# Value projection of the first attention: PSUM bank use and its bias-add evacuation

A Trainium2 kernel in raw Bass for eight cores, reviewed for correctness before it was run.

## The reference

~~~python
import numpy as np
import jax
import jax.numpy as jnp
def _softmax(x, axis=-1):
    return jax.nn.softmax(x, axis=axis)
def _gelu(x):
    return jax.nn.gelu(x, approximate=True)
def _silu(x):
    return jax.nn.silu(x)
def _sigmoid(x):
    return jax.nn.sigmoid(x)
def _layernorm(x, axis=-1, eps=1e-5):
    m = jnp.mean(x, axis=axis, keepdims=True)
    v = jnp.var(x, axis=axis, keepdims=True)
    return (x - m) / jnp.sqrt(v + eps)
def _scatter_add(tgt, idx, src, axis=0):
    return tgt.at[idx].add(src)
def _segment_sum(src, seg, n):
    return jax.ops.segment_sum(src, seg, n)
kernel_name = 'mk_seq_postln_d1_jaxref_2048_37e4fd'
def setup_inputs(seed: int = 0):
    np.random.seed(seed)
    _w = jnp.asarray
    def _L0_attn_setup():
        import jax, jax.numpy as jnp
        import numpy as np
        D_MODEL = 2048
        HEADS = 16
        HEAD_DIM = D_MODEL // HEADS
        key = jax.random.key(seed)
        k1, k2, k3 = jax.random.split(key, 3)
        B, S = (1, 2048)
        x = jax.random.normal(k1, (B, S, D_MODEL), dtype=jnp.float32)
        Wqkv_w = jax.random.normal(k2, (D_MODEL + 2 * HEAD_DIM, D_MODEL), dtype=jnp.float32) * D_MODEL ** (-0.5)
        Wqkv_b = jnp.zeros((D_MODEL + 2 * HEAD_DIM,), dtype=jnp.float32)
        out_w = jax.random.normal(k3, (D_MODEL, D_MODEL), dtype=jnp.float32) * D_MODEL ** (-0.5)
        out_b = jnp.zeros((D_MODEL,), dtype=jnp.float32)
        return {'x': x, 'Wqkv_w': Wqkv_w, 'Wqkv_b': Wqkv_b, 'out_w': out_w, 'out_b': out_b}
    _L0_attn_in = _L0_attn_setup()
    def _L0_ffn_setup():
        import jax, jax.numpy as jnp
        import numpy as np
        N_HEAD = 16
        N_EMBD = 2048
        R = 8
        HEAD_DIM = N_EMBD // N_HEAD
        D_STD = HEAD_DIM - R
        THRESHOLD = 0.1
        B, T = (4, 1024)
        key = jax.random.key(seed)
        k1, k2, k3, k4, k5 = jax.random.split(key, 5)
        fused_dim = 2 * N_HEAD * D_STD + N_EMBD + 2 * N_HEAD * R
        x = jax.random.normal(k1, (B, T, N_EMBD), dtype=jnp.float32)
        Wa = jax.random.normal(k2, (N_EMBD, fused_dim), dtype=jnp.float32) * 0.02
        Wp = jax.random.normal(k3, (N_EMBD, N_EMBD), dtype=jnp.float32) * 0.02
        w_std = jax.random.uniform(k4, (N_HEAD,), dtype=jnp.float32, minval=0.3, maxval=0.7)
        w_rec = jax.random.uniform(k5, (N_HEAD,), dtype=jnp.float32)
        return {'x': x, 'Wa': Wa, 'Wp': Wp, 'w_std': w_std, 'w_rec': w_rec}
    _L0_ffn_in = _L0_ffn_setup()
    _d = {
        "L0_attn_x": _L0_attn_in["x"],
        "L0_attn_Wqkv_w": _L0_attn_in["Wqkv_w"],
        "L0_attn_Wqkv_b": _L0_attn_in["Wqkv_b"],
        "L0_attn_out_w": _L0_attn_in["out_w"],
        "L0_attn_out_b": _L0_attn_in["out_b"],
        "L0_ffn_Wa": _L0_ffn_in["Wa"],
        "L0_ffn_Wp": _L0_ffn_in["Wp"],
        "L0_ffn_w_std": _L0_ffn_in["w_std"],
        "L0_ffn_w_rec": _L0_ffn_in["w_rec"],
    }
    _x0 = _d["L0_attn_x"]
    _d["L0_attn_x"] = jax.random.normal(jax.random.fold_in(jax.random.key(seed), 1), (8, 2048, 2048), dtype=_x0.dtype)
    del _x0
    return _d
def reference(L0_attn_x, L0_attn_Wqkv_w, L0_attn_Wqkv_b, L0_attn_out_w, L0_attn_out_b, L0_ffn_Wa, L0_ffn_Wp, L0_ffn_w_std, L0_ffn_w_rec):
    def _L0_attn_ref(x, Wqkv_w, Wqkv_b, out_w, out_b):
        import jax, jax.numpy as jnp
        import numpy as np
        D_MODEL = 2048
        HEADS = 16
        HEAD_DIM = D_MODEL // HEADS
        B, S, _ = x.shape
        qkv = jnp.einsum('bsd,ed->bse', x, Wqkv_w) + Wqkv_b
        q = qkv[..., :D_MODEL]
        k = qkv[..., D_MODEL:D_MODEL + HEAD_DIM]
        v = qkv[..., D_MODEL + HEAD_DIM:]
        q = q.reshape(B, S, HEADS, HEAD_DIM)
        scale = 1.0 / np.sqrt(HEAD_DIM)
        scores = jnp.einsum('bqhd,bkd->bhqk', q, k) * scale
        min_val = jnp.finfo(scores.dtype).min
        causal = jnp.tril(jnp.ones((S, S), dtype=bool))
        scores = jnp.where(causal[None, None], scores, min_val)
        attn = jax.nn.softmax(scores, axis=-1)
        ctx = jnp.einsum('bhqk,bkd->bqhd', attn, v)
        ctx = ctx.reshape(B, S, D_MODEL)
        out = jnp.einsum('bsd,ed->bse', ctx, out_w) + out_b
        return out
    def _L0_ffn_ref(x, Wa, Wp, w_std, w_rec):
        import jax, jax.numpy as jnp
        import numpy as np
        N_HEAD = 16
        N_EMBD = 2048
        R = 8
        HEAD_DIM = N_EMBD // N_HEAD
        D_STD = HEAD_DIM - R
        THRESHOLD = 0.1
        B, T = (4, 1024)
        Bx, Tx, C = x.shape
        H, D, Ds, r = (N_HEAD, HEAD_DIM, D_STD, R)
        s_std = jnp.sqrt(jnp.clip(w_std, 1e-08, None))
        s_rec = jnp.sqrt(jnp.clip(w_rec, 1e-08, None))
        col_scale = jnp.concatenate([jnp.repeat(s_std, Ds), jnp.repeat(s_std, Ds), jnp.ones((C,), dtype=x.dtype), jnp.repeat(s_rec, r), jnp.repeat(s_rec, r)])
        Wb = Wa * col_scale[None, :]
        fused = x @ Wb
        q_std_end = H * Ds
        k_std_end = q_std_end + H * Ds
        v_end = k_std_end + C
        q_low_end = v_end + H * r
        def heads(t, d):
            return t.reshape(Bx, Tx, H, d).transpose(0, 2, 1, 3)
        Q_std = heads(fused[..., :q_std_end], Ds)
        K_std = heads(fused[..., q_std_end:k_std_end], Ds)
        V = heads(fused[..., k_std_end:v_end], D)
        Q_low = heads(fused[..., v_end:q_low_end], r)
        K_low = heads(fused[..., q_low_end:], r)
        use_ra = (w_rec > THRESHOLD)[None, :, None, None]
        q_tail = jnp.where(use_ra, K_low, Q_low)
        k_tail = jnp.where(use_ra, Q_low, K_low)
        Qf = jnp.concatenate([Q_std, q_tail], axis=-1)
        Kf = jnp.concatenate([K_std, k_tail], axis=-1)
        scale = 1.0 / jnp.sqrt(jnp.asarray(D, dtype=x.dtype))
        scores = jnp.einsum('bhtd,bhsd->bhts', Qf, Kf) * scale
        causal = jnp.tril(jnp.ones((Tx, Tx), dtype=bool))
        scores = jnp.where(causal[None, None], scores, jnp.finfo(scores.dtype).min)
        attn = jax.nn.softmax(scores, axis=-1)
        out = jnp.einsum('bhts,bhsd->bhtd', attn, V)
        y = out.transpose(0, 2, 1, 3).reshape(Bx, Tx, C)
        return y @ Wp
    x = L0_attn_x
    x = _layernorm(x + _L0_attn_ref(x, L0_attn_Wqkv_w, L0_attn_Wqkv_b, L0_attn_out_w, L0_attn_out_b), axis=-1)
    x = _layernorm(x + _L0_ffn_ref(x, L0_ffn_Wa, L0_ffn_Wp, L0_ffn_w_std, L0_ffn_w_rec), axis=-1)
    return x
~~~

## The kernel before

This version failed with a data race:

~~~text
PsumBankConflict: PSUM bank conflict (core 0): DVE READ(pj1) and the earlier PE WRITE(pj1) both use PSUM bank 5, partitions 0-31, and nothing orders them: the earlier instruction is PE instruction #55 and engine DVE is only synchronized with PE instructions through #32. Two engines may not access one 2048-byte PSUM bank within the same 32-partition quadrant at the same time, reads included and whether or not their bytes overlap (here partitions 0-127 on PE and 0-127 on DVE): the bank is one single-ported RAM per partition and the hardware does not arbitrate. On trn2 the NEFF runs to completion and NRT reports TRAINIUM_NC_ERROR_TYPE_PSUM_COLLISION (NRT_EXEC_COMPLETED_WITH_ERR, code 1004), a colliding read can return corrupted data and a colliding Activation or DVE write is mostly dropped; measured for every pairing of a PE write, an Activation read or write and a DVE read or write in one block, clean across quadrants and across banks. Order the two with a semaphore wait, or put them on different banks. (neuron-cc's scheduler fences such pairs, in a pass concourse does not run; Tile serializes the accesses to each PSUM bank.)
Prior Instruction I-205 :  PE Matmult out=[dt.float32@pj1_set+256:[[512, 128], [1, 128]]] in=[dt.bfloat16@wv1_78_set+768:[[2048, 128], [1, 128]], dt.bfloat16@bufB_73_set+12544:[[32768, 128], [1, 128]]] start_tensor_calc=False stop_tensor_calc=False tile_size=(128, 128) tile_position=(0, 0) 
[cut]
~~~

Parts that the change does not touch are left out, as marked.

~~~python
import math
import contextlib
from collections import deque
import numpy as np
import concourse.bass as bass
import concourse.mybir as mybir
from concourse.bass_utils import run_bass_kernel_spmd
F32 = mybir.dt.float32
BF16 = mybir.dt.bfloat16
AF = mybir.ActivationFunctionType
ALU = mybir.AluOpType
AX = mybir.AxisListType
S = 2048
D = 2048
H = 16
NCH = D // 128
NJ = S // 128
NW = S // 512
ISQ = 1.0 / math.sqrt(128.0)
EPS = 1e-5
ENGINES = ("tensor", "vector", "scalar", "gpsimd", "sync")
CONST0 = 16928
# ... lines 23 to 27 left out
class Prog:
# ... lines 29 to 35 left out
    def do(self, eng, fn, waits=(), inc=None, inc_by=1):
# ... lines 37 to 50 left out
        return tokv
    def pe(self, fn, waits=(), inc=True):
        return self.do("tensor", fn, waits=waits, inc="mm" if inc else None)
    def ve(self, fn, waits=()):
        return self.do("vector", fn, waits=waits, inc="ve")
# ... lines 56 to 63 left out
    def emit(self):
        nc = self.nc
        with contextlib.ExitStack() as es:
            handles = {n: es.enter_context(nc.semaphore(n)) for n in self.counts}
# ... lines 68 to 91 left out
STEPS = head_steps()
NST = len(STEPS)
WIN_END = [max(i for i, s in enumerate(STEPS) if s[0] == w) for w in range(NW)]
WIN_BEG = [min(i for i, s in enumerate(STEPS) if s[0] == w) for w in range(NW)]
# ... lines 96 to 101 left out
def build_program():
    nc = bass.Bass("TRN2", target_bir_lowering=False)
    x_d = nc.dram_tensor("x", [S, D], F32, kind="ExternalInput")
    xT_d = nc.dram_tensor("xT", [NW, 128, NCH, 512], F32, kind="ExternalInput")
    wq_d = nc.dram_tensor("wq", [18, 128, NCH * 128], F32, kind="ExternalInput")
    bqk_d = nc.dram_tensor("bqk", [128, 18], F32, kind="ExternalInput")
    bv_d = nc.dram_tensor("bv", [128, 128], F32, kind="ExternalInput")
    wo_d = nc.dram_tensor("wo", [4, 128, H * 512], F32, kind="ExternalInput")
    bo_d = nc.dram_tensor("bo", [128, D], F32, kind="ExternalInput")
    wqk_d = nc.dram_tensor("wqk", [H, 2, 128, NCH * 128], F32, kind="ExternalInput")
    wv_d = nc.dram_tensor("wv", [H // 2, 128, NCH * 256], F32, kind="ExternalInput")
    wp_d = nc.dram_tensor("wp", [4, 128, H * 512], F32, kind="ExternalInput")
    csel_d = nc.dram_tensor("csel", [128, H], F32, kind="ExternalInput")
    wrec_d = nc.dram_tensor("wrecb", [128, H], F32, kind="ExternalInput")
    out_d = nc.dram_tensor("out", [S, D], F32, kind="ExternalOutput")
    x2_d = nc.dram_tensor("x2_res", [S, D], F32, kind="Internal")
    rr_d = nc.dram_tensor("rr_res", [2 * H, NW, 512], F32, kind="Internal")
    mx_d = nc.dram_tensor("mx_res", [2 * H, 128], F32, kind="Internal")
    P = Prog(nc)
# ... lines 121 to 132 left out
    bqs = const("bqs", [128, H], F32)
    bv = const("bv_sb", [128, 128], F32)
    strip = const("strip", [128, 224], BF16)
    csel = const("csel_sb", [128, H], F32)
# ... lines 137 to 159 left out
    kT = row("kT", 0, S, BF16)
    v1 = row("v1", 4096, S, BF16)
    q1 = [row(f"q1_{i}", 8192 + 4096 * i, S, BF16) for i in range(2)]
    pt1 = [row(f"pt1_{i}", 16384 + 2048 * i, 1024, BF16) for i in range(4)]
# ... lines 164 to 185 left out
    def ps(name, cols):
        return root.enter_context(nc.psum_tensor(name, [128, cols], F32))
    s_ps = [ps("s_ps0", 1024), ps("s_ps1", 1024)]
    pj = [ps("pj0", 512), ps("pj1", 512)]
    c_ps = ps("c_ps", 512)
    l_ps = ps("l_ps", 512)
    banks = [pj[0][:, :], pj[1][:, :], s_ps[0][:, 0:512], s_ps[0][:, 512:1024],
             s_ps[1][:, 0:512], s_ps[1][:, 512:1024], c_ps[:, :], l_ps[:, :]]
    bank_free = [None] * 8
    pj_free = [None, None]
    pj_turn = [0]
    def next_pj():
        b = pj_turn[0] % 2
        pj_turn[0] += 1
        return b
    tok_small = [P.dma("sync", "ini0", bqk[:, :], bqk_d[:, :]),
                 P.dma("sync", "ini1", bv[:, :], bv_d[:, :])]
    tok_cs = P.dma("sync", "ini2", csel[:, :], csel_d[:, :])
    tok_wr = P.dma("sync", "ini3", wrecb[:, :], wrec_d[:, :])
    xT3 = bufB[:, :].rearrange("p (c s) -> p c s", c=NCH)
    tok_x = {}
    def load_x(w, parts):
        n = NCH // parts
        for i in range(parts):
            t = P.dma("gpsimd", f"xt{w}_{i}", xT3[:, i * n:(i + 1) * n, w * 512:(w + 1) * 512],
                      xT_d[w, :, i * n:(i + 1) * n, :])
            for c in range(i * n, (i + 1) * n):
                tok_x[(w, c)] = t
    tok_wk = P.dma("gpsimd", "lwk", wk1[:, :], wq_d[16, :, :])
    load_x(0, 4)
    tok_wv = P.dma("gpsimd", "lwv", wv1[:, :], wq_d[17, :, :])
    ws_tok = [None] * 3
    ws_tok[0] = P.dma("gpsimd", "ws0", ws[0][:, :], wq_d[0, :, :])
# ... lines 219 to 224 left out
    tok_strip = P.ve(lambda v: v.memset(strip[:, 96:128], 1.0), waits=[t0])
    tok_bqs = P.ve(lambda v: v.tensor_scalar_mul(bqs[:, :], bqk[:, 0:H], ISQ), waits=tok_small)
    t0 = P.ve(lambda v: v.tensor_scalar_max(csel[:, :], csel[:, :], 1e-8), waits=[tok_cs])
    tok_m01 = P.ve(lambda v: v.tensor_single_scalar(m01[:, :], wrecb[:, :], 0.1, ALU.is_gt),
# ... lines 229 to 231 left out
    def gen_proj(lhs, rhs, waits_of, evac, free_after=None):
        b = next_pj()
        tok = None
        for c in range(NCH):
            wt = waits_of(c)
            if c == 0:
                wt = wt + [pj_free[b]]
            tok = P.pe(lambda t, c=c, b=b: t.matmul(pj[b][:, :], lhs(c), rhs(c),
                                                    start=(c == 0), stop=(c == NCH - 1)),
                       waits=wt, inc=(c == NCH - 1))
            if c == NCH - 1:
                pj_free[b] = evac(pj[b], tok)
                if free_after is not None:
                    free_after(tok)
# ... lines 246 to 249 left out
    class Att:
# ... lines 251 to 297 left out
        def stats(self, h):
            b = next_pj()
            q, k = self.qbuf(h), self.kbuf(h)
            e = h % 2
            tm = P.pe(lambda t: t.matmul(pj[b][:, 0:S // 8], q[:, 0:S:16], k[:, 0:S:8],
                                         start=True, stop=True),
                      waits=[self.q_ok[(h, w)] for w in range(NW)] +
                            [self.k_ok[(h, w)] for w in range(NW)] + [pj_free[b]])
            tr = P.ve(lambda v: v.reduce_max(mhat[e][:, :], pj[b][:, 0:S // 8], axis=AX.X),
                      waits=[tm, self.mh_out.get(h - 2)])
            pj_free[b] = tr
            r = self.row0 + h
            self.mh_out[h] = P.dma("sync", f"{self.tag}mo{e}", mx_d[r:r + 1, :], mhat[e][:, :],
                                   waits=[tr])
            self.mh_in[h] = P.dma("sync", "mi", mrow[:, :],
                                  mx_d[r:r + 1, :].broadcast_to([128, 128]),
                                  waits=[self.mh_out[h], self.mb_ok.get(h - 1)])
        def shift(self, h):
# ... lines 316 to 321 left out
        def scores(self, g):
# ... lines 323 to 328 left out
            pcs = pieces(w, kind, chunk)
            def mm(t):
                last = None
                for (c, q0, o, n) in pcs:
                    last = t.matmul(sp[:, o:o + n], k[:, c * 128:(c + 1) * 128],
                                    q[:, w * 512 + q0:w * 512 + q0 + n], start=True, stop=True)
                return last
            self.s_tok[g] = P.pe(mm, waits=[self.q_ok[(h, w)], self.k_ok[(h, chunk // 4)],
                                            self.exp_tok.get(g - 2)] +
                                 ([bank_free[2 + 2 * (g % 2)], bank_free[3 + 2 * (g % 2)]]
# ... lines 339 to 345 left out
                                                          bias=mbias[h % 2][:, :]),
                                   waits=[self.s_tok[g], self.mb_ok[h], self.pt_pe[b],
                                          self.pt_ve[b]] + (self.first_pt if g < 4 else []))
            ok = self.exp_tok[g]
            if kind != "full":
                step = pcs[1][2]
                blk = pt[:, 0:2 * step].rearrange("p (b n) -> p b n", b=2)[:, :, 0:128]
                ok = P.gp(lambda g_: g_.affine_select(
                    out=blk, in_=blk, pattern=[[0, 2], [1, 128]], compare_op=ALU.is_ge,
                    fill=0.0, base=0, channel_multiplier=-1), waits=[ok])
            self.p_ok[g] = ok
            self.sums(g)
        def sums(self, g):
            h, i = g // NST, g % NST
            w, kind, chunk = STEPS[i]
            acc = self.acc
            pt = self.pt[g % 4]
            ok = self.p_ok[g]
            first = WIN_BEG[w]
            if w == 0:
                if kind == "a":
                    t1 = P.ve(lambda v: v.tensor_copy(acc[:, 512:1024], pt[:, 0:512]),
                              waits=[ok, self.hl_src_read])
                    t = P.ve(lambda v: v.tensor_add(acc[:, 640:1024], acc[:, 640:1024],
                                                    pt[:, 512:896]), waits=[t1])
                else:
                    t1 = P.ve(lambda v: v.tensor_add(acc[:, 768:1024], acc[:, 768:1024],
                                                     pt[:, 0:256]), waits=[ok, self.acc_ok])
                    t = P.ve(lambda v: v.tensor_add(acc[:, 896:1024], acc[:, 896:1024],
                                                    pt[:, 256:384]), waits=[t1])
            elif i == first:
                self.first_tile = (pt, g % 4)
                return
            elif i == first + 1:
                p0, b0 = self.first_tile
                if kind == "full":
                    t = P.ve(lambda v: v.tensor_add(acc[:, :], p0[:, :], pt[:, :]),
                             waits=[ok, self.p_ok[g - 1], self.hl_src_read])
                else:
                    raise AssertionError
                self.pt_ve[b0] = t
            elif kind == "full":
                t = P.ve(lambda v: v.tensor_add(acc[:, :], acc[:, :], pt[:, :]),
                         waits=[ok, self.acc_ok])
            elif kind == "a":
                P.ve(lambda v: v.tensor_add(acc[:, 0:512], acc[:, 0:512], pt[:, 0:512]),
                     waits=[ok, self.acc_ok])
                t = P.ve(lambda v: v.tensor_add(acc[:, 640:1024], acc[:, 640:1024],
                                                pt[:, 512:896]))
            else:
                P.ve(lambda v: v.tensor_add(acc[:, 256:512], acc[:, 256:512], pt[:, 0:256]),
                     waits=[ok, self.acc_ok])
                t = P.ve(lambda v: v.tensor_add(acc[:, 896:1024], acc[:, 896:1024],
                                                pt[:, 256:384]))
            self.acc_ok = t
            self.pt_ve[g % 4] = t
            if i == WIN_END[w]:
                if w > 0:
                    t = P.ve(lambda v: v.tensor_add(acc[:, 0:512], acc[:, 0:512],
                                                    acc[:, 512:1024]), waits=[t])
                self.fold_ok = t
        def split_hi(self, w):
            src = self.acc[:, 512:1024] if w == 0 else self.acc[:, 0:512]
            self.hi_ok = P.ac(lambda s: s.copy(self.hi[:, :], src),
                              waits=[self.fold_ok, self.hl_free])
        def split_lo(self, w):
            src = self.acc[:, 512:1024] if w == 0 else self.acc[:, 0:512]
            self.lo_ok = P.ve(lambda v: v.tensor_sub(self.lo[:, :], src, self.hi[:, :]),
                              waits=[self.hi_ok, self.fold_ok, self.hl_free])
            self.hl_src_read = self.lo_ok
        def lsum(self, h, w):
            band = strip[:, 96 - 32 * w:224 - 32 * w]
            def mm(t):
                t.matmul(l_ps[:, :], band, self.hi[:, :], start=(w == 0), stop=False)
                return t.matmul(l_ps[:, :], band, self.lo[:, :], start=False, stop=(w == NW - 1))
            self.l_tok[h] = P.pe(mm, waits=[self.hi_ok, self.lo_ok, tok_strip] +
                                 ([self.r_tok.get(h - 1), bank_free[7]] if w == 0 else []))
            self.hl_free = self.l_tok[h]
        def recip(self, h):
            self.r_tok[h] = P.ve(lambda v: v.reciprocal(self.r4[:, :], l_ps[:, :]),
                                 waits=[self.l_tok[h], self.ro_tok.get(h - 1)])
            self.ro_tok[h] = P.dma("sync", f"{self.tag}ro", rr_d[self.row0 + h, :, :],
                                   self.r4[0:128:32, :], waits=[self.r_tok[h]])
        def bcast(self, h, w, rb=None):
            n = (h * NW + w) % len(self.rb)
            rb = rb or self.rb[n]
            self.rb_ok[(h, w)] = P.dma("sync", f"{self.tag}bc{w}", rb[:, :],
                                       rr_d[self.row0 + h, w:w + 1, :].broadcast_to([128, 512]),
                                       waits=[self.ro_tok[h], self.rb_free[n]])
        def norm(self, h, w, rb=None):
            n = (h * NW + w) % len(self.rb)
            m = (h * NW + w) % len(self.cf)
            rb = rb or self.rb[n]
            t = P.ve(lambda v: v.tensor_mul(self.ctx[:, h * S + w * 512:h * S + (w + 1) * 512],
                                            self.cf[m][:, :], rb[:, :]),
                     waits=[self.rb_ok[(h, w)], self.cf_ok[(h, w)]] + self.ctx_guard)
            self.rb_free[n] = t
            self.cf_free[m] = t
            self.norm_tok[(h, w)] = t
        def values(self, g):
            h, i = g // NST, g % NST
            w, kind, chunk = STEPS[i]
            pt = self.pt[g % 4]
            pcs = pieces(w, kind, chunk)
            beg, end = i == WIN_BEG[w], i == WIN_END[w]
            def mm(t):
                last = None
                for n_, (c, q0, o, n) in enumerate(pcs):
                    last = t.matmul(c_ps[:, q0:q0 + n], self.vbuf(h)[:, c * 128:(c + 1) * 128],
                                    pt[:, o:o + n], start=(beg and n_ == 0),
                                    stop=(end and n_ == 1))
                return last
            t = P.pe(mm, waits=[self.p_ok[g], self.v_ok[(h, chunk)], self.v_ok[(h, chunk + 1)]] +
                     ([self.c_free, bank_free[6]] if beg else []))
            self.pt_pe[g % 4] = t
            self.pv_done[h] = t
            if end:
                m = (h * NW + w) % len(self.cf)
                self.c_free = P.ac(lambda s: s.copy(self.cf[m][:, :], c_ps[:, :]),
                                   waits=[t, self.cf_free[m]])
                self.cf_ok[(h, w)] = self.c_free
        L_AT = {4: 0, 6: 1, 12: 2}
        def side(self, g):
            h, i = g // NST, g % NST
            if i in WIN_END:
                self.split_lo(WIN_END.index(i))
            if h > 0:
                if i == 1:
                    self.recip(h - 1)
                if i in self.norm_at:
                    self.norm(h - 1, self.norm_at[i])
                if i in self.bc_at:
                    self.bcast(h - 1, self.bc_at[i])
        def run(self, target):
            n = H * NST
            self.scores(0)
            for g in range(n):
                h, i = g // NST, g % NST
                if g + 1 < n:
                    self.scores(g + 1)
                if i in WIN_END:
                    self.split_hi(WIN_END.index(i))
                self.side(g)
                self.feed(target(h, i))
                self.values(g)
                if i in self.L_AT:
                    self.lsum(h, self.L_AT[i])
                if i == 0 and h > 0:
                    self.lsum(h - 1, 3)
        def tail(self):
            self.lsum(H - 1, 3)
            self.recip(H - 1)
            for w in range(NW):
                self.bcast(H - 1, w, self.rb_tail[w])
            for w in range(NW):
                self.norm(H - 1, w, self.rb_tail[w])
    at1 = Att("a1", 0, lambda h: kT, lambda h: q1[h % 2], lambda h: v1, bufA, pt1, acc1, hi1,
              lo1, cf1, rb1, r41, {3: 0, 4: 1, 6: 2, 7: 3}, {6: 0, 7: 1, 9: 2, 10: 3},
              rb1 + [row("rt1_0", 32768, 512, F32), row("rt1_1", 34816, 512, F32)])
    def xt(c, w):
        return bufB[:, c * S + w * 512:c * S + (w + 1) * 512]
    def load_ws(n, src, tok_free):
        ws_tok[n % 3] = P.dma("gpsimd", f"ws{n % 3}", ws[n % 3][:, :], src, waits=[tok_free])
    def q1_group(h, w):
        wt = ws[h % 3]
        lw = ws_tok[h % 3]
        def evac(b, tok):
            at1.q_ok[(h, w)] = P.ac(lambda s: s.activation(
                q1[h % 2][:, w * 512:(w + 1) * 512], b[:, :], AF.Identity,
                bias=bqs[:, h:h + 1], scale=ISQ),
                waits=[tok, tok_bqs, at1.s_done.get((h - 2, w))])
            return at1.q_ok[(h, w)]
        def after(tok):
            if w == NW - 1 and h + 3 < H:
                load_ws(h + 3, wq_d[h + 3, :, :], tok)
            if w == NW - 1 and h == H - 1:
                at1.proj_end = tok
        return gen_proj(lambda c: wt[:, c * 128:(c + 1) * 128], lambda c: xt(c, w),
                        lambda c: [lw, tok_x[(w, c)]], evac, after)
    def k1_group(w):
        def evac(b, tok):
            t = P.ac(lambda s: s.activation(kT[:, w * 512:(w + 1) * 512], b[:, :], AF.Identity,
                                            bias=bqk[:, 16:17]), waits=[tok] + tok_small)
            for h in range(H):
                at1.k_ok[(h, w)] = t
            return t
        return gen_proj(lambda c: wk1[:, c * 128:(c + 1) * 128], lambda c: xt(c, w),
                        lambda c: [tok_wk, tok_x[(w, c)]], evac)
    def v1_group(w):
        b = next_pj()
        t = None
        for j in range(4):
            def mm(te, j=j):
                last = None
                for c in range(NCH):
                    s0 = c * S + w * 512 + j * 128
                    last = te.matmul(pj[b][:, j * 128:(j + 1) * 128], bufB[:, s0:s0 + 128],
                                     wv1[:, c * 128:(c + 1) * 128],
                                     start=(c == 0), stop=(c == NCH - 1))
                return last
            tm = P.pe(mm, waits=[tok_wv, tok_x[(w, NCH - 1)], pj_free[b]])
            o = (4 * w + j) * 128
            t = P.ve(lambda v, o=o, j=j: v.tensor_add(v1[:, o:o + 128],
                                                      pj[b][:, j * 128:(j + 1) * 128], bv[:, :]),
                     waits=[tm] + tok_small)
            for h in range(H):
                at1.v_ok[(h, 4 * w + j)] = t
        pj_free[b] = t
    for w in range(NW):
        run(k1_group(w))
        v1_group(w)
        run(q1_group(0, w))
    at1.stats(0)
    run(q1_group(1, 0))
    run(q1_group(1, 1))
    at1.used = 32.0
    def stream1():
        for h in range(1, H):
            for w in range(2 if h == 1 else 0, NW):
                for u in q1_group(h, w):
                    yield u
                if w == NW - 1:
                    at1.insert(8.0, lambda h=h: at1.stats(h))
                    at1.insert(30.0, lambda h=h: at1.shift(h))
                    yield 0.0
    at1.stream = stream1()
    LEAD1 = 36.0
    def target1(h, i):
        return 64.0 * h + LEAD1 + 64.0 * (i + 1) / NST
    ztok = [None] * 4
    ztok[3] = P.dma("sync", "zl3", zs[3][:, :], x_d[3 * 128:4 * 128, :])
    at1.run(target1)
    def outproj(att, ctx, wbuf, w_tok, resid, first_z, zfree, bias_tok, finish):
        turn = [0]
        state = {"zrel": [None] * 4, "sq": None}
        def next_bank():
            b = turn[0] % 8
            turn[0] += 1
            return b
        def heads(b, j, ew, hs, waits, inc):
            def mm(t):
                last = None
                for h in hs:
                    last = t.matmul(banks[b], ctx[:, h * S + j * 128:h * S + (j + 1) * 128],
                                    wbuf[:, (ew * H + h) * 512:(ew * H + h + 1) * 512],
                                    start=(h == 0), stop=(h == H - 1))
                return last
            return P.pe(mm, waits=waits, inc=inc)
        def load_z(j, waits):
            ztok[j % 4] = P.dma("sync", f"zl{j % 4}", zs[j % 4][:, :],
                                resid[j * 128:(j + 1) * 128, :], waits=waits)
        def add_bias(j):
            if bias_tok is not None:
                z = zs[j % 4]
                ztok[j % 4] = P.gp(lambda g: g.tensor_add(z[:, :], z[:, :], bo[:, :]),
                                   waits=[ztok[j % 4], bias_tok])
        def evict(b, j, ew, tok):
            z, e = zs[j % 4], j % 4 % 2
            zc = z[:, ew * 512:(ew + 1) * 512]
            cs, cq = cols(j)
            t = P.ve(lambda v: v.scalar_tensor_tensor(zc, banks[b], 1.0, zc, op0=ALU.mult,
                                                      op1=ALU.add, accum_out=cs[:, ew:ew + 1]),
                     waits=[tok, ztok[j % 4]])
            bank_free[b] = t
            state["stt"] = t
            state["sq"] = P.ac(lambda s: s.activation(sqs[:, :], zc, AF.Square,
                                                      accum_out=cq[:, ew:ew + 1]),
                               waits=[t, state["sq"]])
            state[("sq", j)] = state["sq"]
            state[("stt", j)] = t
        def cols(j):
            return zsum4[j % 4], zsq4[j % 4]
        def layernorm(j):
            e = j % 2
            z = zs[j % 4]
            cs, cq = cols(j)
            a = P.ve(lambda v: v.reduce_sum(lsum[e][:, :], cs[:, :], axis=AX.X),
                     waits=[state[("stt", j)]])
            a = P.ve(lambda v: v.tensor_scalar_mul(lnm[e][:, :], lsum[e][:, :], -1.0 / D),
                     waits=[a])
            a = P.ve(lambda v: v.tensor_scalar(lms[e][:, :], lnm[e][:, :], lnm[e][:, :], EPS,
                                               op0=ALU.mult, op1=ALU.subtract), waits=[a])
            q = P.ve(lambda v: v.reduce_sum(lsq[e][:, :], cq[:, :], axis=AX.X),
                     waits=[state[("sq", j)]])
            a = P.ve(lambda v: v.scalar_tensor_tensor(lvar[e][:, :], lsq[e][:, :], 1.0 / D,
                                                      lms[e][:, :], op0=ALU.mult,
                                                      op1=ALU.subtract), waits=[a, q])
            a = P.ve(lambda v: v.reciprocal(lrec[e][:, :], lvar[e][:, :]), waits=[a])
            a = P.ac(lambda s: s.activation(linv[e][:, :], lrec[e][:, :], AF.Sqrt), waits=[a])
            a = P.ve(lambda v: v.tensor_scalar(z[:, :], z[:, :], lnm[e][:, :], linv[e][:, :],
                                               op0=ALU.add, op1=ALU.mult), waits=[a])
            state["zrel"][j % 4] = finish(j, z, a)
        for j in first_z:
            load_z(j, zfree)
        for ew in range(4):
            bs = [next_bank() for _ in range(4)]
            if ew == 0:
                for j in range(4):
                    heads(bs[j], j, 0, range(H - 1),
                          [att.norm_tok[(H - 2, NW - 1)], w_tok[0], bank_free[bs[j]]], False)
                    if j == 0:
                        att.tail()
                        bank_free[7] = att.r_tok[H - 1]
                        if bias_tok is not None:
                            bias_tok = bias_tok()
                        for jj in (3, 0, 1, 2):
                            add_bias(jj)
                ts = [heads(bs[j], j, 0, [H - 1], [att.norm_tok[(H - 1, NW - 1)]], True)
                      for j in range(4)]
                for j in range(4):
                    evict(bs[j], j, 0, ts[j])
            else:
                for j in range(4):
                    t = heads(bs[j], j, ew, range(H), [w_tok[ew], bank_free[bs[j]]], True)
                    evict(bs[j], j, ew, t)
                    if ew == 3:
                        state[("pe", j)] = t
        for j in range(4):
            state["pe"] = state[("pe", j)]
            layernorm(j)
            if j + 4 < NJ:
                load_z(j + 4, state["zrel"][j])
                add_bias(j + 4)
        for j in range(4, NJ):
            for ew in range(4):
                b = next_bank()
                t = heads(b, j, ew, range(H), [bank_free[b]], True)
                evict(b, j, ew, t)
                state["pe"] = t
            layernorm(j)
            if j + 4 < NJ:
                load_z(j + 4, state["zrel"][j % 4])
                add_bias(j + 4)
        return state["zrel"], state["pe"]
    zsum4 = [const(f"zs4_{i}", [128, 4], F32) for i in range(4)]
    zsq4 = [const(f"zq4_{i}", [128, 4], F32) for i in range(4)]
    wo_tok = [P.dma("gpsimd", f"big{ew}", bufB[:, ew * H * 512:(ew + 1) * H * 512],
                    wo_d[ew, :, :], waits=[at1.proj_end]) for ew in range(4)]
    load_ws(0, wqk_d[0, 0, :, :], at1.proj_end)
    load_ws(1, wqk_d[0, 1, :, :], at1.proj_end)
    load_ws(2, wqk_d[1, 0, :, :], at1.proj_end)
    tok_wv2 = [P.dma("gpsimd", "lwk", wv2[:, :], wv_d[0, :, :], waits=[at1.proj_end])]
    n1 = H * NST
    for i in (0, 1):
        bank_free[i] = pj_free[i]
        bank_free[2 + i] = at1.exp_tok[n1 - 2]
        bank_free[4 + i] = at1.exp_tok[n1 - 1]
    bank_free[6] = at1.c_free
    def load_bo():
        return P.dma("sync", "bo", bo[:, :], bo_d[:, :],
                     waits=[at1.norm_tok[(H - 1, w)] for w in range(NW)])
    x2t_ok = [None] * NJ
    st1 = {"bf": [None, None], "tp": [None, None]}
    def finish1(j, z, tok):
        jb = j % 2
        tok_store = P.dma("sync", f"st{j % 4}", x2_d[j * 128:(j + 1) * 128, :], z[:, :],
                          waits=[tok])
        tok_bf = P.ac(lambda s: s.copy(x2bf[jb][:, :], z[:, :]),
                      waits=[tok, st1["tp"][jb]])
        st1["tp"][jb] = P.dma(
            "sync", f"tp{jb}",
            bufA[:, :].rearrange("p (c s) -> p c s", c=NCH)[:, :, j * 128:(j + 1) * 128],
            x2bf[jb][:, :].rearrange("p (c f) -> p c f", c=NCH),
            waits=[tok_bf], transpose=True)
        x2t_ok[j] = st1["tp"][jb]
        return [tok_store, tok_bf]
    zrel1, c1_end = outproj(at1, bufA, bufB, wo_tok, x_d, [0, 1, 2],
                            [at1.pv_done[H - 1], at1.acc_ok], load_bo, finish1)
    at2 = Att("a2", H, lambda h: k2[h % 2], lambda h: q2[h % 2], lambda h: v2[h % 3], bufB, pt2,
              acc2, hi2, lo2, cf2, rb2, r42, {3: 0, 5: 1, 7: 2, 9: 3}, {5: 0, 7: 1, 9: 2, 11: 3},
              rb2 + [row("rt2_0", 36864, 512, F32), row("rt2_1", 38912, 512, F32),
                     row("rt2_2", 40960, 512, F32)])
    at2.ctx_guard = [c1_end]
    at2.first_pt = zrel1[0] + zrel1[1] + zrel1[2] + zrel1[3]
    pj_free[0], pj_free[1] = bank_free[0], bank_free[1]
    def slot(h, which):
        return (2 * h + which) % 3
    blend_ok = {}
    def blend(h):
        qt = ws[slot(h, 0)][:, :].rearrange("p (c e) -> p c e", c=NCH)[:, :, 120:128]
        kt = ws[slot(h, 1)][:, :].rearrange("p (c e) -> p c e", c=NCH)[:, :, 120:128]
        lt = ltmp[:, :].rearrange("p (c e) -> p c e", c=NCH)
        a = P.ve(lambda v: v.tensor_sub(lt, kt, qt),
                 waits=[ws_tok[slot(h, 0)], ws_tok[slot(h, 1)], tok_m01, blend_ok.get(h - 1)])
        a = P.ve(lambda v: v.tensor_scalar_mul(lt, lt, m01[:, h:h + 1]), waits=[a])
        P.ve(lambda v: v.tensor_add(qt, qt, lt), waits=[a])
        blend_ok[h] = P.ve(lambda v: v.tensor_sub(kt, kt, lt), waits=[a])
    def x2_waits(w):
        return [x2t_ok[4 * w + j] for j in range(4)]
    zguard = {("q", 0): zrel1[0], ("k", 0): zrel1[0], ("k", 1): zrel1[2], ("q", 1): zrel1[3]}
    vguard = [zrel1[1], zrel1[1] + zrel1[2], zrel1[2]]
    def qk2_group(h, w, kind):
        which = 0 if kind == "q" else 1
        wt = ws[slot(h, which)]
        buf = (q2 if kind == "q" else k2)[h % 2]
        col = (colq if kind == "q" else colk)
        def evac(b, tok):
            prev = at2.s_done.get((h - 2, w if kind == "q" else NW - 1))
            t = P.ac(lambda s: s.activation(buf[:, w * 512:(w + 1) * 512], b[:, :], AF.Copy,
                                            scale=col[:, h:h + 1]),
                     waits=[tok, tok_cq, prev] + zguard[(kind, h % 2)])
            (at2.q_ok if kind == "q" else at2.k_ok)[(h, w)] = t
            return t
        def after(tok):
            if w == NW - 1:
# ... lines 751 to 760 left out
    def v2_pair(g, t0):
        b = next_pj()
        tok = None
        for n in range(2 * NCH):
            tt, c = n // NCH, n % NCH
            s0 = c * S + (t0 + tt) * 128
            wt = [tok_wv2[0], x2t_ok[t0 + tt]] + ([pj_free[b]] if n == 0 else [])
            tok = P.pe(lambda t, tt=tt, c=c, s0=s0: t.matmul(
                pj[b][:, tt * 256:(tt + 1) * 256], bufA[:, s0:s0 + 128],
                wv2[:, c * 256:(c + 1) * 256], start=(c == 0), stop=(c == NCH - 1)),
                waits=wt, inc=(n == 2 * NCH - 1))
            if n == 2 * NCH - 1:
                for i in range(2):
                    h = 2 * g + i
                    src = pj[b][:, :].rearrange("p (t f) -> p t f", t=2)[:, :, i * 128:(i + 1) * 128]
                    dst = v2[h % 3][:, t0 * 128:(t0 + 2) * 128].rearrange("p (t f) -> p t f", t=2)
                    te = P.ve(lambda v, src=src, dst=dst: v.tensor_copy(dst, src),
                              waits=[tok, at2.pv_done.get(h - 3)] + vguard[h % 3])
                    at2.v_ok[(h, t0)] = te
                    at2.v_ok[(h, t0 + 1)] = te
                pj_free[b] = te
                if t0 == NJ - 2 and g + 1 < H // 2:
                    tok_wv2[0] = P.dma("gpsimd", "lwk", wv2[:, :], wv_d[g + 1, :, :], waits=[tok])
# ... lines 784 to 822 left out
    for i in (0, 1):
        bank_free[i] = pj_free[i]
        bank_free[2 + i] = at2.exp_tok[n1 - 2]
        bank_free[4 + i] = at2.exp_tok[n1 - 1]
# ... lines 827 to 840 left out
_NC_CACHE = None
def kernel(L0_attn_x, L0_attn_Wqkv_w, L0_attn_Wqkv_b, L0_attn_out_w, L0_attn_out_b,
           L0_ffn_Wa, L0_ffn_Wp, L0_ffn_w_std, L0_ffn_w_rec):
    global _NC_CACHE
    if _NC_CACHE is None:
        _NC_CACHE = build_program()
# ... lines 847 to 870 left out
    base = {
        "wq": np.stack([chunked(wqT[:, e * 128:(e + 1) * 128]) for e in range(18)]),
        "bqk": np.ascontiguousarray(bqkv.reshape(18, 128).T),
        "bv": np.ascontiguousarray(np.broadcast_to(bqkv[17 * 128:18 * 128][None, :], (128, 128))),
        "wo": np.stack([chunked(woT[:, e * 512:(e + 1) * 512]) for e in range(4)]),
        "bo": np.ascontiguousarray(
            np.broadcast_to(np.asarray(L0_attn_out_b, dtype=f)[None, :], (128, D))),
        "wqk": np.stack(heads),
        "wv": np.stack([chunked(wa[:, 3840 + g * 256:3840 + (g + 1) * 256])
                        for g in range(H // 2)]),
        "wp": np.stack([chunked(wp[:, e * 512:(e + 1) * 512]) for e in range(4)]),
        "csel": np.concatenate([np.broadcast_to(wstd[None, :], (120, H)),
                                np.broadcast_to(wrec[None, :], (8, H))], axis=0).copy(),
        "wrecb": np.ascontiguousarray(np.broadcast_to(wrec[None, :], (128, H))),
    }
    in_maps = []
# ... lines 887 to 896 left out
~~~

## The change

The value projection of each 512-token window builds four 128-token blocks side by side in one PSUM bank. The earlier version evacuated each block as soon as its matmuls ended, so VectorE read the bank while TensorE filled the next block. The new version issues all four accumulation groups first. It then drains the whole bank with one VectorE add, broadcasting the bias over the four blocks and publishing one token for all four chunks.

~~~diff
--- before.py
+++ after.py
@@ -542,13 +542,15 @@
                     last = te.matmul(pj[b][:, j * 128:(j + 1) * 128], bufB[:, s0:s0 + 128],
                                      wv1[:, c * 128:(c + 1) * 128],
                                      start=(c == 0), stop=(c == NCH - 1))
                 return last
-            tm = P.pe(mm, waits=[tok_wv, tok_x[(w, NCH - 1)], pj_free[b]])
-            o = (4 * w + j) * 128
-            t = P.ve(lambda v, o=o, j=j: v.tensor_add(v1[:, o:o + 128],
-                                                      pj[b][:, j * 128:(j + 1) * 128], bv[:, :]),
-                     waits=[tm] + tok_small)
+            t = P.pe(mm, waits=[tok_wv, tok_x[(w, NCH - 1)], pj_free[b]])
+        o = 4 * w * 128
+        t = P.ve(lambda v: v.tensor_add(
+            v1[:, o:o + 512].rearrange("p (j f) -> p j f", j=4),
+            pj[b][:, :].rearrange("p (j f) -> p j f", j=4),
+            bv[:, :].unsqueeze(1).broadcast_to([128, 4, 128])), waits=[t] + tok_small)
+        for j in range(4):
             for h in range(H):
                 at1.v_ok[(h, 4 * w + j)] = t
         pj_free[b] = t
     for w in range(NW):
~~~

## The check

The check is the build for the chip, then a run in the instruction-level simulator with its race detector on. The run must end, and the outputs must be finite and agree with the reference within bounds. The ways it can end:

A. it passes
B. a data race: two accesses to the same memory (SBUF, PSUM or DRAM) that nothing orders, a PSUM bank conflict among them
C. a semaphore race: a wait that different increments can meet, or an increment or clear that is not ordered with a wait and can change what the wait sees
D. deadlock or hang: instructions wait on each other for ever, whether the build finds the cycle, the simulator stops, or the run times out
E. NaN or inf turns up in an output or on the way
F. wrong values: finite, but they differ from the reference by more than the check allows
G. a read of memory that was never written or still holds another tile's data, or an access out of bounds
H. the build refuses the kernel: no space, an operand or instruction that the hardware rules do not allow, or a check of the builder such as low-precision accumulation
I. the chip stops the program with an error

## The review, before the run

**The changed bank.** `pj[b]` is one 2 KiB bank. The Trainium skill (PSUM — Partial Sum Buffer) states that two engines on one bank and quadrant collide even at disjoint columns, so tokens must cover the whole bank.
- In window 0, `k1_group` uses pj0 (16 matmuls) and `v1_group` uses pj1 (matmuls 17 to 80). The old j=0 read knew PE only through #32, while #55 was writing j=2.
- Now `t` leaves the loop holding the j=3 token, and `waits=[t] + tok_small` is evaluated before `t` is rebound. VectorE therefore starts after #80.
- The next user of the bank waits on `pj_free[b] = t`, which is now the VectorE token. All four groups wait on the old `pj_free[b]`, so there is no cycle.

**Four groups in one bank.** Each j sets `start` at c=0. That clears written-bits across the bank but not data, and the previous group has already stopped. `v2_pair` uses the same pattern with two groups.

**Shapes and indices.**
- Output is `v1[:, o:o + 512]` with `o = 4 * w * 128`, viewed as [128,4,128]. PSUM is viewed the same way, and the bias is [128,1,128] broadcast to [128,4,128].
- Block j lands at `(4w+j)*128`, as before.
- There is one PSUM input and an fp32 add with bf16 output. The lambda's `o` and `b` are locals set once per call, so late emission is safe.
- `unsqueeze(1)` appears nowhere else in the visible code, leaving a small build risk.
- `v_ok[(h, 4 * w + j)]` is still filled for 16 chunks and 16 heads.

**Other PSUM banks, since the old run stopped early.**
- `gen_proj` waits on `pj_free[b]` at c=0, and ScalarE reads after the c=15 token. An inserted `stats` takes the other bank, and its `reduce_max` token becomes `pj_free`.
- `v2_pair` reads only after matmul 32 of 32, and the second copy's token frees the bank.
- Scores wait on `exp_tok.get(g-2)`, which covers both banks of `s_ps[g%2]`.
- `c_ps`: the copy waits on the last values matmul, and the next window waits on `c_free`.
- `l_ps`: `lsum(h-1,3)` is at step 0, `recip` at step 1, and `lsum(h,0)` at step 4 waits on `r_tok`.
- `outproj`: `evict` waits on the matmul, and reuse waits on `bank_free[b]`. Handover tokens come from `pj_free`, the last two exps, `c_free` and `r_tok`. `n1` is even, so `exp_tok[n1-2]` matches `s_ps[0]`.

**SBUF hazards.**
- v1 matmuls wait only on `tok_x[(w, NCH - 1)]`, but `k1_group(w)` has already made PE wait for every part.
- `acc`: the next head's step 0 is issued before the last window's split. It writes columns 512:1024, while the split reads 0:512, so they are disjoint.
- `hi`/`lo`: splits at steps 1, 5, 11, 19 alternate with `lsum` at 4, 6, 12 and the next head's 0. Each split sees the right `hl_free`.
- `rb`: at equal steps `side` calls `norm` before `bcast`, so the captured `rb_free` is current.
- `cf`: at1 needs at least six slots, because copies at steps 1 and 5 precede the norms at 6 to 10. The allocation is not shown.

**Semaphores.** PE and VectorE counts come from one engine each. Reused DMA semaphores (`ws`, `ro`, `bc`, `st`, `tp` among them) have their previous transfer consumed before the next is issued. The change removes three VectorE increments per window, and tokens are derived from counts.

**Numerics.** Scores are around unit size, so the sampled maximum is a safe shift. The row sum is carried as a bf16 hi/lo pair, and the layernorm variance includes eps. The change leaves the arithmetic as it was.

**Least trust:** the hand-placed overlapping rows (`rt1_0`, `cf1`, `zs`), whose full map is not visible. The edited lines themselves close the reported conflict.

Chances: A 74%, B 10%, C 2%, D 3%, E 1%, F 4%, G 2%, H 3%, I 1%.

Forecast: A.

## The result

The version failed with a data race.

~~~text
RaceCondition: Single-core race (core 0)
WRITE(acc1_88) without proper synchronization with prior op READ(acc1_88) which is DVE instruction #44, but this WRITE is only synchronized with DVE instructions through #43.
Prior Instruction I-12048 : DVE TensorTensor out=[dt.float32@acc1_88_set:[[1024, 128], [1, 512]]] in=[dt.float32@acc1_88_set:[[1024, 128], [1, 512]], dt.float32@acc1_88_set+512:[[1024, 128], [1, 512]]] op=AluOpType.add  update:S[ve]++1
Current Instruction I-12050 : DVE TensorCopy out=[dt.float32@acc1_88_set+512:[[1024, 128], [1, 512]]] in=[dt.bfloat16@pt1_0_84_set:[[1024, 128], [1, 512]]]  update:S[ve]++1
~~~

## The repair

A later version passed the same check. Against the failing version:

~~~diff
--- before.py
+++ after.py
@@ -359,19 +359,19 @@
             h, i = g // NST, g % NST
             w, kind, chunk = STEPS[i]
             acc = self.acc
             pt = self.pt[g % 4]
             ok = self.p_ok[g]
             first = WIN_BEG[w]
             if w == 0:
                 if kind == "a":
                     t1 = P.ve(lambda v: v.tensor_copy(acc[:, 512:1024], pt[:, 0:512]),
-                              waits=[ok, self.hl_src_read])
+                              waits=[ok, self.hl_src_read, self.fold_ok])
                     t = P.ve(lambda v: v.tensor_add(acc[:, 640:1024], acc[:, 640:1024],
                                                     pt[:, 512:896]), waits=[t1])
                 else:
                     t1 = P.ve(lambda v: v.tensor_add(acc[:, 768:1024], acc[:, 768:1024],
                                                      pt[:, 0:256]), waits=[ok, self.acc_ok])
                     t = P.ve(lambda v: v.tensor_add(acc[:, 896:1024], acc[:, 896:1024],
                                                     pt[:, 256:384]), waits=[t1])
             elif i == first:
                 self.first_tile = (pt, g % 4)
~~~

## Why

**The fault lies outside the edited projection.** It is a write-after-read on `acc1` between two VectorE instructions in `sums`: the fold that ends a head's last window, and the copy that opens the next head.

**The two instructions.** At `i == WIN_END[w]` with `w > 0`, `sums` issues `tensor_add(acc[:, 0:512], acc[:, 0:512], acc[:, 512:1024])` with `waits=[t]`. It reads columns 512:1024. Its token is kept only in `self.fold_ok`. The next `sums` call is step 0 of the next head, where `w == 0` and `kind == "a"`. It issues `v.tensor_copy(acc[:, 512:1024], pt[:, 0:512])` with `waits=[ok, self.hl_src_read]`. The message shows this pair: a TensorTensor add with an input at `acc1_88_set+512`, then a TensorCopy whose output starts there.

**Why neither wait covers the fold.**
- `hl_src_read` is stale. In `run`, `self.scores(g + 1)` comes before `split_hi` and `side(g)`, and `scores` ends in `self.sums(g)`. When step 0 of the next head is issued, window 3's `split_lo` has not been. So `hl_src_read` still holds window 2's `lo_ok`, which is older than the fold.
- `ok` is the `affine_select` token. It waits on the exp, which waits on `s_tok`, `mb_ok[h]`, `pt_pe[b]` and `pt_ve[b]`. The `pt_ve` entry comes from four steps earlier. None of the visible tokens is the fold's.

**The arithmetic.** Instruction #43 fits the last accumulate add, because the fold itself waited on it through `waits=[t]`. The fold is #44, and the copy adds no newer VectorE wait.

The trip can be counted. Windows of 2, 4, 6 and 8 steps give 20 per head, if each full step covers two key chunks. `sums` then issues 4 + 6 + 8 + 10 = 28 VectorE instructions in head 0. To these add 3 `split_lo`, 4 `v1_group` adds, 2 `stats` reductions (heads 0 and 1; `mb_ok[h]` must exist for head 1's step 0) and 4 visible setup instructions. That makes 41, so three would lie in lines left out. A second head would add 28 more, so the race is at the change from head 0 to head 1. `pt1_0` agrees, since 20 % 4 is 0.

**Relation to the change.** Both lines were in the version before. That run stopped earlier, on the PSUM conflict in `v1_group`. The new run reports a later fault instead, which fits the edit having closed the first one.

**The repair.** The copy now waits on `[ok, self.hl_src_read, self.fold_ok]`. At that point `fold_ok` is the token of window 3's fold, so the copy cannot start before the fold has finished reading. This is a real ordering on the exact instruction named, and the later version passed. It is the only line in the diff.

The other reuse of the buffer needs nothing more. At `i == first + 1`, the add over `acc[:, :]` waits on `hl_src_read`, which by then is the previous window's `lo_ok`, and `split_lo` waits on `fold_ok`.

**Not settled.** The first values of `fold_ok` and `hl_src_read`, `shift` and `head_steps` are in lines left out. The exact split of the three uncounted instructions is therefore unknown.

## On a chip

Harm on a chip is not settled. The Trainium skill (VectorE: DVE Perf Modes) reports stale same-engine read-after-write with no semaphore between the two instructions, and says an instruction that is not held may start before the previous one has drained. It gives no measurement of write-after-read, and its drain picture has the last input consumed first, so damage here may never appear; if the copy did overtake the fold, head 0's window 3 row sums would be wrong.

## The review in hindsight

The review closed the right buffer with the wrong reader: "It writes columns 512:1024, while the split reads 0:512, so they are disjoint." It had already seen that the next head's step 0 is issued before the last window's split, which makes `hl_src_read` stale. It then treated the splits as the only readers of `acc`.

The fold in `sums` also reads the buffer, and its third operand is `acc[:, 512:1024]`, the very columns the copy overwrites. Listing every instruction with `acc` as an input would have shown it. So would asking who waits on `fold_ok`: in the printed code only `split_hi` and `split_lo` do, and neither had yet been issued for that window.

Both instructions are on VectorE. The review did not ask whether issue order on one engine was enough, although nearly every dependent VectorE pair in the printed code carries an explicit token. The place named as deserving least trust, the overlapping rows, was not where the run failed. The analysis of `pj[b]` in `v1_group` was sound, and the PSUM conflict did not return. Letter B received 10%.

## What to carry to other kernels

When a run stopped at its first race, the rest of the program is still unchecked, so clearing that race only lets the check go further. For each overwrite of an accumulator, list every earlier reader by column range, in-place folds included, and find the token that covers each. A "last reader" variable is only as new as the last call that set it, so in a software pipeline check the issue order before trusting it. Sharing VectorE did not order the two instructions here: the detector refused a write-after-read between two VectorE instructions that no wait ordered.
